# A change to a kernel

A Trainium2 kernel in raw Bass. Each change is traced through the code before it is run; then its result is given, and at the end why.

## The inputs

The reference program's inputs, by name, type and shape:

~~~text
x: float32 [128, 128, 256]
adj: int32 [128, 128, 128]
L0_gnn_weight: float32 [3, 256, 256]
L0_gnn_w_ih: float32 [768, 256]
L0_gnn_w_hh: float32 [768, 256]
L0_gnn_b_ih: float32 [768]
L0_gnn_b_hh: float32 [768]
L1_gnn_W: float32 [256, 256]
L1_gnn_a: float32 [1, 512]
~~~

## The kernel

This version passes the check below. Parts that the changes do not touch are left out, as marked.

~~~python
from contextlib import ExitStack
import concourse.bass as bass
from concourse import mybir
F32 = mybir.dt.float32
F32R = mybir.dt.float32r
F16 = mybir.dt.float16
I32 = mybir.dt.int32
ALU = mybir.AluOpType
ACT = mybir.ActivationFunctionType
AX_X = mybir.AxisListType.X
P = 128
D = 256
KC = D // P
GROUP = 4
T = GROUP * P
LAYERS = 3
GATES = 3 * KC
# ... lines 18 to 20 left out
HSCALE = 2048.0
STEPS = ("hn0", "r0", "in0", "z0", "hn1", "r1", "in1", "z1")
SIDE = {
# ... lines 24 to 65 left out
    (5, 2): [("neighbours", 0, 0, 0, 1), ("stats_gnn", 1, 1)],
    (5, 3): [("residual", 0, 1, 0)],
    (5, 4): [("first_transpose", 0, 1, 1), ("update", 1, 2, 0, 0)],
    (5, 5): [("neighbours", 0, 0, 1, 1), ("stats_att", 0, 0)],
# ... lines 70 to 78 stand in the diff
    return p * 4 + 2 * a + c + 1
def per_graph(p, a, b):
    return p * 8 + 4 * a + b + 1
def per_gate(p, a, layer, c):
    return p * 12 + 4 * layer + 2 * a + c + 1
def per_later_layer(p, a, layer, c):
    return p * 8 + 4 * (layer - 1) + 2 * a + c + 1
def per_load(p):
    return p * 16 + 16
def wait_reached(engine, semaphore, count):
    if not (isinstance(count, int) and count < 1):
        engine.wait_ge(semaphore, count)
def graph_blocks(nc, x, adj, weight, w_ih, w_hh, b_ih, b_hh, att_w, att_a, out):
    graphs = x.shape[0]
    pairs = graphs // (2 * GROUP)
    assert x.shape[1:] == (P, D) and weight.shape[0] == LAYERS and graphs == pairs * 2 * GROUP
    ctx = ExitStack()
    with ctx:
        def sb(name, shape, dtype):
            return ctx.enter_context(nc.sbuf_tensor(name, shape, dtype))
        def sem(name):
            return ctx.enter_context(nc.semaphore(name))
# ... lines 101 to 106 left out
        wa_lo = sb("wa_lo", [P, KC, D + 2], F32R)
        bih = sb("bih", [P, GATES], F32)
        bhh = sb("bhh", [P, GATES], F32)
        b_rz = sb("b_rz", [P, 4], F32)
# ... lines 111 to 116 stand in the diff
            raw_ih = tmp("raw_ih", [P, GATES, D])
            raw_hh = tmp("raw_hh", [P, GATES, D])
            raw_w = tmp("raw_w", [P, LAYERS, KC, D])
            raw_att = tmp("raw_att", [P, KC, D])
            att_col = tmp("att_col", [P, 2, KC])
# ... lines 122 to 134 stand in the diff
            fills += [("att", k, 0) for k in range(KC)]
            plain = len([f for f in fills if f[0] in ("ih", "w")])
            fills += [("wi", (layer, k), part) for layer in range(LAYERS) for k in range(KC) for part in range(2)]
            COLS = (slice(0, 2 * D), slice(2 * D, 3 * D))
            HALF = (slice(0, 3 * P), slice(3 * P, 6 * P))
# ... lines 140 to 169 stand in the diff
                            for j in range(3):
                                last = nc.tensor.transpose(bank[:, j * P:(j + 1) * P],
                                                           raw_ih[:, 3 * which + j, where * P:(where + 1) * P], ident[:])
                        elif what == "w":
                            for j in range(KC):
                                last = nc.tensor.transpose(bank[:, j * P:(j + 1) * P],
                                                           raw_w[:, where, j, which * P:(which + 1) * P], ident[:])
                        elif what == "hh":
                            for j in range(4 if which == 0 else 2):
                                last = nc.tensor.transpose(bank[:, j * P:(j + 1) * P],
                                                           raw_hh[:, 4 * which + j, where * P:(where + 1) * P], ident[:])
                        elif what == "att":
# ... lines 182 to 187 stand in the diff
                        else:
                            layer, k = where
                            cols = COLS[which]
                            pe.wait_ge(bank_read, plain)
                            for e in range(KC):
                                last = nc.tensor.matmul(bank[:, 0:cols.stop - cols.start],
# ... lines 194 to 204 left out
                def _(act):
                    for n, fill in enumerate(fills):
                        if fill[0] in ("ih", "w"):
                            continue
                        hi, _, scale = split_target(*fill)
# ... lines 210 to 215 stand in the diff
                        dve.wait_ge(bank_full, n + 1)
                        bank = banks[n % 4]
                        if what == "ih":
                            nc.vector.tensor_copy(ih_t[:, where, HALF[which]], bank[:, 0:3 * P]).then_inc(bank_read, 1)
                        elif what == "w":
                            nc.vector.tensor_copy(w_t[:, where, which, :], bank[:, 0:D]).then_inc(bank_read, 1)
                        else:
                            hi, lo, scale = split_target(what, where, which)
# ... lines 224 to 252 stand in the diff
        hn_b = [sb(f"hn_b{c}", [P, T], F32) for c in range(2)]
        tanh_r = [sb(f"tanh_r{c}", [P, T], F32) for c in range(2)]
        tanh_z = [sb(f"tanh_z{c}", [P, T], F32) for c in range(2)]
        n_pre = [sb(f"n_pre{c}", [P, T], F32) for c in range(2)]
# ... lines 257 to 259 left out
        prob = sb("prob", [P, GROUP, P], F32)
        pt_hi = sb("pt_hi", [P, GROUP, P], F32R)
        pt_lo = sb("pt_lo", [P, GROUP, P], F32R)
        row_max = sb("row_max", [P, GROUP], F32)
# ... lines 264 to 344 stand in the diff
                    sp.dma_start(dram_group(out_v, index), x_res[a][:]).then_inc(out_stored[a], 16)
                def load_att(p, a):
                    index = sp.snap(p * 2 + a)
                    wait_reached(sp, out_stored[a], per_load(p - 1))
                    sp.dma_start(x_res[a][:], dram_group(x_v, index)).then_inc(x_res_loaded[a], 16)
                    wait_reached(sp, mask_ready, per_group(p - 1, a))
                    sp.dma_start(adj_att[a][:], dram_group(adj_v, index)).then_inc(adj_att_loaded[a], 16)
# ... lines 352 to 364 stand in the diff
                pair(pairs - 1)
                for a in range(2):
                    store(pairs - 1, a)
                for a in range(2):
                    sp.wait_ge(out_stored[a], per_load(pairs - 1))
            @block.tensor
            def _(pe):
                def products(bank_ap, terms):
                    todo = [m for w_hi, w_lo, d_hi, d_lo in terms for m in ((w_hi, d_hi), (w_hi, d_lo), (w_lo, d_hi))]
                    for i, (w, d) in enumerate(todo):
                        last = nc.tensor.matmul(bank_ap, w, d, start=(i == 0), stop=(i == len(todo) - 1))
                    return last
                def gate(p, a, layer, name, c):
                    n = per_gate(p, a, layer, c)
                    row = {"hn": 4, "r": 0, "in": 4, "z": 2}[name] + c
                    cols = slice(row * P, (row + 1) * P)
                    from_h = [(wh_hi[:, k, cols], wh_lo[:, k, cols], ht_hi[layer % 2][a][:, k, :],
                               ht_lo[layer % 2][a][:, k, :]) for k in range(KC)]
                    from_nb = [(wi_hi[:, layer, k, cols], wi_lo[:, layer, k, cols], nb_hi[a][:, k, :],
                                nb_lo[a][:, k, :]) for k in range(KC)]
                    if name == "hn":
                        if c == 0 and layer == 0:
                            pe.wait_ge(first_ht_lo_ready, per_chunk(p, a, 1))
                        elif c == 0:
                            pe.wait_ge(ht_lo_ready, per_later_layer(p, a, layer, 1))
                        wait_reached(pe, hn_ready, n - 1)
                        products(hn_bank[:], from_h).then_inc(hn_done, 1)
                    elif name == "r":
                        wait_reached(pe, tanh_r_ready, n - 1)
                        if c == 0:
                            pe.wait_ge(nb_lo_ready, per_gate(p, a, layer, 1))
                        products(r_bank[:], from_h + from_nb).then_inc(r_done, 1)
                    elif name == "in":
                        wait_reached(pe, n_pre_ready, n - 1)
                        products(in_bank[:], from_nb).then_inc(in_done, 1)
                    else:
                        wait_reached(pe, tanh_z_ready, n - 1)
                        products(z_bank[:], from_h + from_nb).then_inc(z_done, 1)
# ... lines 403 to 442 left out
                def neighbours(p, a, layer, c):
# ... lines 444 to 447 left out
                    else:
                        pe.wait_ge(h_lo_ready, per_later_layer(p, a, layer, c))
                    wait_reached(pe, nb_lo_ready, n - 1)
                    for b in range(GROUP):
                        block_ap = nb_bank[:, b * P:(b + 1) * P]
                        nc.tensor.matmul(block_ap, h_hi[a][:, c, b, :], adj_s[a][:, b, :], start=True, stop=False)
                        last = nc.tensor.matmul(block_ap, h_lo[a][:, c, b, :], adj_s[a][:, b, :],
# ... lines 455 to 466 stand in the diff
                    pe.wait_ge(wh_lo_ready, per_graph(p, a, GROUP - 1))
                    wait_reached(pe, pt_lo_ready, per_group(p, a) - 1)
                    for b in range(GROUP):
                        last = nc.tensor.transpose(s_bank[:, b * P:(b + 1) * P],
                                                   s12[a][:, b, 1:2].broadcast_to([P, P]), ident[:])
                    last.then_inc(s2_done, 1)
                def probs_transpose(p, a):
                    pe.wait_ge(prob_ready, per_group(p, a))
                    for b in range(GROUP):
# ... lines 476 to 488 stand in the diff
                    "first_transpose": first_transpose, "transpose": transpose, "residual": residual,
                    "att_transpose": att_transpose, "neighbours": neighbours, "project": project, "scores": scores,
                    "probs_transpose": probs_transpose, "attend": attend})
            @block.scalar
            def _(act):
                def gate(p, a, layer, name, c):
                    n = per_gate(p, a, layer, c)
                    if name == "hn":
                        act.wait_ge(hn_done, n)
                        wait_reached(act, rn_ready, n - 2)
                        nc.scalar.activation(hn_b[c][:], hn_bank[:], ACT.Identity,
                                             bias=b_hn[:, c:c + 1]).then_inc(hn_ready, 1)
                    elif name == "r":
                        act.wait_ge(r_done, n)
                        wait_reached(act, rn_ready, n - 2)
                        nc.scalar.activation(tanh_r[c][:], r_bank[:], ACT.Tanh, bias=b_rz[:, c:c + 1],
                                             scale=0.5).then_inc(tanh_r_ready, 1)
                    elif name == "z":
                        act.wait_ge(n_pre_ready, n)
                        wait_reached(act, h_ready, n - 2)
                        nc.scalar.activation(n_out[c][:], n_pre[c][:], ACT.Tanh,
                                             bias=bih[:, 4 + c:5 + c]).then_inc(n_ready, 1)
                        act.wait_ge(z_done, n)
                        wait_reached(act, zdiff_ready, n - 2)
                        nc.scalar.activation(tanh_z[c][:], z_bank[:], ACT.Tanh, bias=b_rz[:, 2 + c:3 + c],
                                             scale=0.5).then_inc(tanh_z_ready, 1)
                def split_state(p, a, layer, c):
# ... lines 516 to 538 stand in the diff
                    norm("att", x_res[a], relu_att, relu_att_ready)
                def first_transpose(p, a, c):
                    act.wait_ge(first_t_done, per_chunk(p, a, c))
                    nc.scalar.activation(ht[a][:, c, :], t_bank[:], ACT.Copy)
                    nc.scalar.activation(ht_hi[0][a][:, c, :], t_bank[:], ACT.Copy).then_inc(first_ht_hi_ready, 1)
                def transpose(p, a, layer, c):
                    act.wait_ge(t_done, per_later_layer(p, a, layer, c))
                    nc.scalar.activation(h_hi[a][:, c].rearrange("p b t -> p (b t)"), t_bank[:], ACT.Copy,
                                         scale=HSCALE).then_inc(h_hi_ready, 1)
                def neighbours(p, a, layer, c):
                    act.wait_ge(nb_done, per_gate(p, a, layer, c))
                    nc.scalar.activation(nb_hi[a][:, c, :], nb_bank[:], ACT.Copy).then_inc(nb_hi_ready, 1)
                def att_transpose(p, a, c):
                    act.wait_ge(att_t_done, per_chunk(p, a, c))
                    wait_reached(act, wh_done, per_graph(p, a, 0) - 1)
# ... lines 554 to 560 stand in the diff
                    for b in range(GROUP):
                        last = nc.scalar.activation(prob[:, b, :], score[:, b, :], ACT.Exp,
                                                    bias=minus_max[:, b:b + 1], accum_out=row_sum[:, b:b + 1])
                    last.then_inc(prob_ready, 1)
                def probs_transpose(p, a):
                    act.wait_ge(probs_t_done, per_group(p, a))
# ... lines 567 to 573 stand in the diff
            @block.vector
            def _(dve):
                def low_part(lo, whole, hi, ready):
                    nc.vector.tensor_tensor(lo, whole, hi.bitcast(F32), ALU.subtract).then_inc(ready, 1)
                def gate(p, a, layer, name, c):
                    n = per_gate(p, a, layer, c)
                    if name == "r":
                        dve.wait_ge(hn_ready, n)
                        dve.wait_ge(tanh_r_ready, n)
                        wait_reached(dve, n_ready, n - 2)
                        nc.vector.scalar_tensor_tensor(n_pre[c][:], tanh_r[c][:], 1.0, hn_b[c][:], ALU.add,
                                                       ALU.mult).then_inc(rn_ready, 1)
                    elif name == "in":
                        dve.wait_ge(rn_ready, n)
                        dve.wait_ge(in_done, n)
                        nc.vector.tensor_tensor(n_pre[c][:], n_pre[c][:], in_bank[:], ALU.add).then_inc(n_pre_ready, 1)
                def update(p, a, layer, c):
# ... lines 591 to 596 left out
                    nc.vector.scalar_tensor_tensor(diff[c][:], tanh_z[c][:], 1.0, diff[c][:], ALU.add,
                                                   ALU.mult).then_inc(zdiff_ready, 1)
                    dve.wait_ge(zdiff_ready, n)
                    nc.vector.scalar_tensor_tensor(ht[a][:, c, :], diff[c][:], 0.5, n_out[c][:], ALU.mult,
                                                   ALU.add).then_inc(h_ready, 1)
                def split_state(p, a, layer, c):
# ... lines 603 to 626 stand in the diff
                    statistics("att", x_res[a])
                def first_transpose(p, a, c):
                    dve.wait_ge(first_ht_hi_ready, per_chunk(p, a, c))
                    low_part(ht_lo[0][a][:, c, :], t_bank[:], ht_hi[0][a][:, c, :], first_ht_lo_ready)
                def transpose(p, a, layer, c):
                    dve.wait_ge(h_hi_ready, per_later_layer(p, a, layer, c))
# ... lines 633 to 641 left out
                def neighbours(p, a, layer, c):
                    dve.wait_ge(nb_hi_ready, per_gate(p, a, layer, c))
                    low_part(nb_lo[a][:, c, :], nb_bank[:], nb_hi[a][:, c, :], nb_lo_ready)
                def att_transpose(p, a, c):
                    dve.wait_ge(ut_hi_ready, per_chunk(p, a, c))
# ... lines 647 to 654 stand in the diff
                    wait_reached(dve, probs_t_done, n - 1)
                    nc.vector.tensor_scalar(prob[:], adj_att[a][:], 0.0, MASKED, ALU.is_equal,
                                            ALU.mult).then_inc(mask_ready, 1)
# ... lines 658 to 681 left out
                             pt_hi[:].rearrange("p b t -> p (b t)"), pt_lo_ready)
                def attend(p, a, half):
                    dve.wait_ge(attend_done, per_chunk(p, a, half))
# ... lines 685 to 732 stand in the diff
    import numpy as _np
    import concourse.bacc as _bacc
    from concourse import mybir as _mybir
# ... lines 736 to 746 left out
~~~

## The check

Each version is built for the chip and then run in the instruction-level simulator with its race detector on. The run must end, and the outputs must be finite and agree with the reference within bounds. A version can fail by a data race, a semaphore race, a deadlock, NaN or inf, wrong values, a read of memory that it has not written, or a refusal by the build. The simulator fills memory that was never written with NaN and refuses most reads of bytes that still belong to an earlier tile.

## Change 1, to the kernel above

~~~diff
--- before.py
+++ after.py
@@ -70,9 +70,14 @@
     (5, 6): [("apply_gnn", 1, 1)],
     (5, 7): [("split_gnn", 1, 1), ("apply_att", 0, 0)],
 }
-PROLOGUE = [("stats_gnn", 0, 0), ("apply_gnn", 0, 0), ("split_gnn", 0, 0), ("first_transpose", 0, 0, 0),
-            ("first_transpose", 0, 1, 0), ("stats_gnn", 1, 0), ("neighbours", 0, 0, 0, 0), ("neighbours", 0, 0, 1, 0),
-            ("apply_gnn", 1, 0), ("split_gnn", 1, 0)]
+HEAD = [("first_transpose", 0, 0), ("neighbours", 0, 0, 0), ("stats_gnn", 1), ("first_transpose", 0, 1),
+        ("neighbours", 0, 0, 1), ("apply_gnn", 1), ("split_gnn", 1)]
+TAIL = [("residual", 1, 0), ("update", 1, 2, 1), ("residual", 1, 1), ("att_transpose", 0, 0), ("stats_att", 1),
+        ("att_transpose", 0, 1), ("project", 0, 0), ("project", 0, 1), ("project", 0, 2), ("project", 0, 3),
+        ("apply_att", 1), ("scores", 0), ("att_transpose", 1, 0), ("att_transpose", 1, 1), ("softmax", 0),
+        ("project", 1, 0), ("project", 1, 1), ("project", 1, 2), ("project", 1, 3),
+        ("probs_transpose", 0), ("scores", 1), ("softmax", 1), ("attend", 0, 0), ("attend", 0, 1), ("probs_transpose", 1),
+        ("attend", 1, 0), ("attend", 1, 1)]
 def per_group(p, a):
     return p * 2 + a + 1
 def per_chunk(p, a, c):
@@ -111,6 +116,99 @@
         b_hn = sb("b_hn", [P, KC], F32)
         consts = sb("consts", [P, 4, GROUP], F32)
         quarter, per_d, eps, minus_half = (consts[:, i, :] for i in range(4))
+        def both(name, shape, dtype):
+            return [sb(f"{name}{a}", shape, dtype) for a in range(2)]
+        x_in = both("x_in", [P, GROUP, D], F32)
+        adj_in = both("adj_in", [P, GROUP, P], I32)
+        adj_s = both("adj_s", [P, GROUP, P], F16)
+        h_hi = both("h_hi", [P, KC, GROUP, P], F16)
+        h_lo = both("h_lo", [P, KC, GROUP, P], F16)
+        relu_gnn = sb("relu_gnn", [P, GROUP, D], F32)
+        KINDS = ("gnn", "att")
+        stats = {k: sb(f"stats_{k}", [P, GROUP, 6], F32) for k in KINDS}
+        ln_all = {k: sb(f"ln_{k}", [P, 11, GROUP], F32) for k in KINDS}
+        ln = {k: [ln_all[k][:, i, :] for i in range(11)] for k in KINDS}
+        x_in_loaded = [sem(f"x_in_loaded{a}") for a in range(2)]
+        adj_in_loaded = [sem(f"adj_in_loaded{a}") for a in range(2)]
+        relu_gnn_ready, first_h_hi_ready = sem("relu_gnn_ready"), sem("first_h_hi_ready")
+        adj_s_ready, first_h_lo_ready = sem("adj_s_ready"), sem("first_h_lo_ready")
+        stats_ready = {k: sem(f"stats_{k}_ready") for k in KINDS}
+        ln_step = {k: sem(f"ln_step_{k}") for k in KINDS}
+        LN_STEPS = 10
+        nb_done, first_t_done = sem("nb_done"), sem("first_t_done")
+        x_v = x.rearrange("(n b) t d -> n t b d", b=GROUP)
+        out_v = out.rearrange("(n b) t d -> n t b d", b=GROUP)
+        adj_v = adj.rearrange("(n b) s t -> n s b t", b=GROUP)
+        def dram_group(view, index):
+            return view[bass.ds(index, 1)].rearrange("n t b d -> (n t) b d")
+        def exists(p):
+            return not isinstance(p, int) or 0 <= p < pairs
+        def load_gnn(sp, p, a):
+            index = sp.snap(p * 2 + a)
+            wait_reached(sp, relu_gnn_ready, per_group(p - 1, a))
+            sp.dma_start(x_in[a][:], dram_group(x_v, index)).then_inc(x_in_loaded[a], 16)
+            wait_reached(sp, adj_s_ready, per_group(p - 1, a))
+            sp.dma_start(adj_in[a][:], dram_group(adj_v, index)).then_inc(adj_in_loaded[a], 16)
+        def statistics(kind, source):
+            for b in range(GROUP):
+                last = nc.vector.bn_stats(stats[kind][:, b, :], source[:, b, :])
+            last.then_inc(stats_ready[kind], 1)
+        def stats_gnn(dve, p, a):
+            dve.wait_ge(x_in_loaded[a], per_load(p))
+            wait_reached(dve, ln_step["gnn"], (per_group(p, a) - 1) * LN_STEPS)
+            statistics("gnn", x_in[a])
+            dve.wait_ge(adj_in_loaded[a], per_load(p))
+            wait_reached(dve, nb_done, per_gate(p - 1, a, 2, 1))
+            nc.vector.tensor_scalar(adj_s[a][:], adj_in[a][:], 0.0, 1.0 / HSCALE, ALU.not_equal,
+                                    ALU.mult).then_inc(adj_s_ready, 1)
+        def split_gnn(dve, p, a):
+            dve.wait_ge(first_h_hi_ready, per_group(p, a))
+            for c in range(KC):
+                last = nc.vector.scalar_tensor_tensor(h_lo[a][:, c], relu_gnn[:, :, c * P:(c + 1) * P], HSCALE,
+                                                      h_hi[a][:, c], ALU.mult, ALU.subtract)
+            last.then_inc(first_h_lo_ready, 1)
+        def norm(kind, source, target, ready):
+            rstd, shift = ln[kind][7], ln[kind][9]
+            for b in range(GROUP):
+                last = nc.scalar.activation(target[:, b, :], source[:, b, :], ACT.Relu,
+                                            bias=shift[:, b:b + 1], scale=rstd[:, b:b + 1])
+            last.then_inc(ready, 1)
+        def apply_gnn(act, p, a):
+            wait_reached(act, first_t_done, per_chunk(p, a, 0) - 1)
+            wait_reached(act, first_h_lo_ready, per_group(p, a) - 1)
+            act.wait_ge(ln_step["gnn"], per_group(p, a) * LN_STEPS)
+            norm("gnn", x_in[a], relu_gnn, relu_gnn_ready)
+            wait_reached(act, nb_done, per_gate(p - 1, a, 2, 1))
+            act.wait_ge(relu_gnn_ready, per_group(p, a))
+            for c in range(KC):
+                last = nc.scalar.activation(h_hi[a][:, c], relu_gnn[:, :, c * P:(c + 1) * P], ACT.Copy,
+                                            scale=HSCALE)
+            last.then_inc(first_h_hi_ready, 1)
+        def norm_factors(pool, kind, p, a, last_read):
+            base = (per_group(p, a) - 1) * LN_STEPS
+            st = stats[kind]
+            total, gap, m2, gap2, gap2_4, m2_d, var, rstd, scaled, shift, var_eps = ln[kind]
+            step = ln_step[kind]
+            pool.wait_ge(stats_ready[kind], per_group(p, a))
+            wait_reached(pool, last_read, per_group(p, a) - 1)
+            nc.gpsimd.tensor_tensor(total, st[:, :, 1], st[:, :, 4], ALU.add).then_inc(step, 1)
+            nc.gpsimd.tensor_tensor(gap, st[:, :, 1], st[:, :, 4], ALU.subtract).then_inc(step, 1)
+            nc.gpsimd.tensor_tensor(m2, st[:, :, 2], st[:, :, 5], ALU.add).then_inc(step, 1)
+            pool.wait_ge(step, base + 2)
+            nc.gpsimd.tensor_tensor(scaled, total, minus_half, ALU.mult)
+            nc.gpsimd.tensor_tensor(gap2, gap, gap, ALU.mult).then_inc(step, 1)
+            pool.wait_ge(step, base + 3)
+            nc.gpsimd.tensor_tensor(m2_d, m2, per_d, ALU.mult).then_inc(step, 1)
+            pool.wait_ge(step, base + 4)
+            nc.gpsimd.tensor_tensor(gap2_4, gap2, quarter, ALU.mult).then_inc(step, 1)
+            pool.wait_ge(step, base + 6)
+            nc.gpsimd.tensor_tensor(var, gap2_4, m2_d, ALU.add).then_inc(step, 1)
+            pool.wait_ge(step, base + 7)
+            nc.gpsimd.tensor_tensor(var_eps, var, eps, ALU.add).then_inc(step, 1)
+            pool.wait_ge(step, base + 8)
+            nc.gpsimd.tensor_tensor(rstd, var_eps, minus_half, ALU.pow).then_inc(step, 1)
+            pool.wait_ge(step, base + 9)
+            nc.gpsimd.tensor_tensor(shift, scaled, rstd, ALU.mult).then_inc(step, 1)
         with ExitStack() as setup:
             def tmp(name, shape, dtype=F32):
                 return setup.enter_context(nc.sbuf_tensor(name, shape, dtype))
@@ -122,13 +220,13 @@
             ih_t = tmp("ih_t", [P, KC, 3 * D])
             w_t = tmp("w_t", [P, LAYERS, KC, D])
             banks = [setup.enter_context(nc.psum_tensor(f"setup_bank{i}", [P, 512], F32)) for i in range(4)]
-            loaded = setup.enter_context(nc.semaphore("loaded"))
+            LOADS = ("ih", "w", "hh", "att", "col", "bih", "bhh")
+            loaded = {what: setup.enter_context(nc.semaphore(f"{what}_loaded")) for what in LOADS}
             ident_ready = setup.enter_context(nc.semaphore("ident_ready"))
             bank_full = setup.enter_context(nc.semaphore("bank_full"))
             hi_ready = setup.enter_context(nc.semaphore("hi_ready"))
             bank_read = setup.enter_context(nc.semaphore("bank_read"))
             bias_step = setup.enter_context(nc.semaphore("bias_step"))
-            LOADS = 7
             fills = [("ih", k, half) for k in range(KC) for half in range(2)]
             fills += [("w", layer, k) for layer in range(LAYERS) for k in range(KC)]
             fills += [("hh", k, part) for k in range(KC) for part in range(2)]
@@ -140,30 +238,34 @@
             with nc.Block() as block:
                 @block.sync
                 def _(sp):
-                    sp.dma_start(raw_ih[:], w_ih.rearrange("(c p) e -> p c e", p=P)).then_inc(loaded, 16)
-                    sp.dma_start(raw_w[:], weight.rearrange("l (c p) e -> p l c e", p=P)).then_inc(loaded, 16)
-                    sp.dma_start(raw_hh[:], w_hh.rearrange("(c p) e -> p c e", p=P)).then_inc(loaded, 16)
-                    sp.dma_start(raw_att[:], att_w.rearrange("(c p) f -> p c f", p=P)).then_inc(loaded, 16)
+                    sp.dma_start(raw_ih[:], w_ih.rearrange("(c p) e -> p c e", p=P)).then_inc(loaded["ih"], 16)
+                    sp.dma_start(raw_w[:], weight.rearrange("l (c p) e -> p l c e", p=P)).then_inc(loaded["w"], 16)
+                    sp.dma_start(raw_hh[:], w_hh.rearrange("(c p) e -> p c e", p=P)).then_inc(loaded["hh"], 16)
+                    sp.dma_start(raw_att[:], att_w.rearrange("(c p) f -> p c f", p=P)).then_inc(loaded["att"], 16)
+                    load_gnn(sp, 0, 0)
                     with nc.allow_non_contiguous_dma(reason="small vectors, once"):
-                        sp.dma_start(att_col[:], att_a.rearrange("o (w k p) -> p (o w) k", w=2, p=P)).then_inc(loaded, 16)
-                        sp.dma_start(bih[:], b_ih.rearrange("(c p) -> p c", p=P)).then_inc(loaded, 16)
-                        sp.dma_start(bhh[:], b_hh.rearrange("(c p) -> p c", p=P)).then_inc(loaded, 16)
+                        sp.dma_start(att_col[:], att_a.rearrange("o (w k p) -> p (o w) k", w=2, p=P)).then_inc(loaded["col"], 16)
+                        sp.dma_start(bih[:], b_ih.rearrange("(c p) -> p c", p=P)).then_inc(loaded["bih"], 16)
+                        sp.dma_start(bhh[:], b_hh.rearrange("(c p) -> p c", p=P)).then_inc(loaded["bhh"], 16)
+                    load_gnn(sp, 0, 1)
                 @block.gpsimd
                 def _(pool):
                     nc.gpsimd.memset(ident[:], 0.0).then_inc(ident_ready, 1)
                     nc.gpsimd.memset(quarter, 0.25)
                     nc.gpsimd.memset(per_d, 1.0 / D)
                     nc.gpsimd.memset(eps, EPS)
-                    nc.gpsimd.memset(minus_half, -0.5)
-                    pool.wait_ge(ident_ready, 1)
+                    nc.gpsimd.memset(minus_half, -0.5).then_inc(ident_ready, 1)
+                    pool.wait_ge(ident_ready, 2)
                     nc.gpsimd.affine_select(out=ident[:], in_=ident[:], compare_op=ALU.not_equal, fill=1.0, base=0,
                                             pattern=[[-1, P]], channel_multiplier=1).then_inc(ident_ready, 1)
+                    norm_factors(pool, "gnn", 0, 0, relu_gnn_ready)
                 @block.tensor
                 def _(pe):
-                    pe.wait_ge(ident_ready, 2)
-                    pe.wait_ge(loaded, 16 * LOADS)
+                    pe.wait_ge(ident_ready, 3)
                     for n, (what, where, which) in enumerate(fills):
                         bank = banks[n % 4]
+                        if what in loaded:
+                            pe.wait_ge(loaded[what], 16)
                         if n >= 4:
                             pe.wait_ge(bank_read, n - 3)
                         if what == "ih":
@@ -182,6 +284,7 @@
                             for j in range(KC):
                                 last = nc.tensor.transpose(bank[:, j * P:(j + 1) * P],
                                                            raw_att[:, j, where * P:(where + 1) * P], ident[:])
+                            pe.wait_ge(loaded["col"], 16)
                             for j in range(KC):
                                 last = nc.tensor.matmul(bank[:, D:D + 2], raw_att[:, j, where * P:(where + 1) * P],
                                                         att_col[:, :, j], start=(j == 0), stop=(j == KC - 1))
@@ -210,6 +313,8 @@
                         act.wait_ge(bank_full, n + 1)
                         nc.scalar.activation(hi, banks[n % 4][:, 0:hi.shape[-1]], ACT.Copy,
                                              scale=scale).then_inc(hi_ready, 1)
+                        if n == plain + 11:
+                            apply_gnn(act, 0, 0)
                 @block.vector
                 def _(dve):
                     for n, (what, where, which) in enumerate(fills):
@@ -224,29 +329,27 @@
                             dve.wait_ge(hi_ready, n - plain + 1)
                             nc.vector.scalar_tensor_tensor(lo, bank[:, 0:lo.shape[-1]], scale, hi.bitcast(F32),
                                                            ALU.mult, ALU.subtract).then_inc(bank_read, 1)
+                        if n == plain + 7:
+                            stats_gnn(dve, 0, 0)
+                        if n == plain + 12:
+                            split_gnn(dve, 0, 0)
+                    for what in ("bih", "bhh"):
+                        dve.wait_ge(loaded[what], 16)
                     nc.vector.tensor_tensor(b_rz[:], bih[:, 0:4], bhh[:, 0:4], ALU.add).then_inc(bias_step, 1)
                     dve.wait_ge(bias_step, 1)
                     nc.vector.tensor_scalar(b_rz[:], b_rz[:], 0.5, None, ALU.mult)
                     nc.vector.tensor_scalar(b_hn[:], bhh[:, 4:6], 0.5, None, ALU.mult)
-        def both(name, shape, dtype):
-            return [sb(f"{name}{a}", shape, dtype) for a in range(2)]
-        x_in = both("x_in", [P, GROUP, D], F32)
         x_res = both("x_res", [P, GROUP, D], F32)
-        adj_in = both("adj_in", [P, GROUP, P], I32)
         adj_att = both("adj_att", [P, GROUP, P], I32)
-        adj_s = both("adj_s", [P, GROUP, P], F16)
         ht = both("ht", [P, KC, T], F32)
         ht_hi = [both(f"ht_hi{q}_", [P, KC, T], F32R) for q in range(2)]
         ht_lo = [both(f"ht_lo{q}_", [P, KC, T], F32R) for q in range(2)]
-        h_hi = both("h_hi", [P, KC, GROUP, P], F16)
-        h_lo = both("h_lo", [P, KC, GROUP, P], F16)
         nb_hi = both("nb_hi", [P, KC, T], F32R)
         nb_lo = both("nb_lo", [P, KC, T], F32R)
         wh_out_hi = both("wh_out_hi", [P, GROUP, D], F32R)
         wh_out_lo = both("wh_out_lo", [P, GROUP, D], F32R)
         s12 = both("s12", [P, GROUP, 2], F32)
         row_scale = both("row_scale", [P, GROUP], F32)
-        relu_gnn = sb("relu_gnn", [P, GROUP, D], F32)
         relu_att = sb("relu_att", [P, GROUP, D], F32)
         ut_hi = sb("ut_hi", [P, KC, T], F32R)
         ut_lo = sb("ut_lo", [P, KC, T], F32R)
@@ -264,81 +367,61 @@
         minus_max = sb("minus_max", [P, GROUP], F32)
         row_sum = sb("row_sum", [P, GROUP], F32)
         row_inv = sb("row_inv", [P, GROUP], F32)
-        KINDS = ("gnn", "att")
-        stats = {k: sb(f"stats_{k}", [P, GROUP, 6], F32) for k in KINDS}
-        ln_all = {k: sb(f"ln_{k}", [P, 11, GROUP], F32) for k in KINDS}
-        ln = {k: [ln_all[k][:, i, :] for i in range(11)] for k in KINDS}
         def bank(name):
             return ctx.enter_context(nc.psum_tensor(name, [P, 512], F32))
         hn_bank, r_bank, in_bank, z_bank = bank("hn_bank"), bank("r_bank"), bank("in_bank"), bank("z_bank")
         nb_bank, t_bank, w_bank, s_bank = bank("nb_bank"), bank("t_bank"), bank("w_bank"), bank("s_bank")
-        x_in_loaded = [sem(f"x_in_loaded{a}") for a in range(2)]
-        adj_in_loaded = [sem(f"adj_in_loaded{a}") for a in range(2)]
+        def project_bank(p, b):
+            return (w_bank, hn_bank, r_bank, in_bank)[b] if isinstance(p, int) and p == pairs - 1 else w_bank
+        def attend_bank(p, half):
+            return (z_bank, nb_bank)[half] if isinstance(p, int) and p == pairs - 1 else w_bank
         x_res_loaded = [sem(f"x_res_loaded{a}") for a in range(2)]
         adj_att_loaded = [sem(f"adj_att_loaded{a}") for a in range(2)]
         out_stored = [sem(f"out_stored{a}") for a in range(2)]
         hn_done, r_done, in_done, z_done = sem("hn_done"), sem("r_done"), sem("in_done"), sem("z_done")
-        nb_done = sem("nb_done")
-        first_t_done, t_done, res_t_done, att_t_done = (sem("first_t_done"), sem("t_done"), sem("res_t_done"),
-                                                        sem("att_t_done"))
+        t_done, res_t_done, att_t_done = sem("t_done"), sem("res_t_done"), sem("att_t_done")
         wh_done, s2_done, probs_t_done, attend_done = (sem("wh_done"), sem("s2_done"), sem("probs_t_done"),
                                                        sem("attend_done"))
         hn_ready, tanh_r_ready, n_ready, tanh_z_ready = (sem("hn_ready"), sem("tanh_r_ready"), sem("n_ready"),
                                                          sem("tanh_z_ready"))
         ht_hi_ready, first_ht_hi_ready = sem("ht_hi_ready"), sem("first_ht_hi_ready")
-        h_hi_ready, first_h_hi_ready = sem("h_hi_ready"), sem("first_h_hi_ready")
+        h_hi_ready = sem("h_hi_ready")
         nb_hi_ready = sem("nb_hi_ready")
-        relu_gnn_ready, relu_att_ready = sem("relu_gnn_ready"), sem("relu_att_ready")
+        relu_att_ready = sem("relu_att_ready")
         ut_hi_ready, wh_hi_ready, prob_ready, pt_hi_ready = (sem("ut_hi_ready"), sem("wh_hi_ready"),
                                                              sem("prob_ready"), sem("pt_hi_ready"))
         rn_ready, n_pre_ready, diff_ready, zdiff_ready, h_ready = (sem("rn_ready"), sem("n_pre_ready"),
                                                                    sem("diff_ready"), sem("zdiff_ready"),
                                                                    sem("h_ready"))
         ht_lo_ready, first_ht_lo_ready = sem("ht_lo_ready"), sem("first_ht_lo_ready")
-        h_lo_ready, first_h_lo_ready = sem("h_lo_ready"), sem("first_h_lo_ready")
-        nb_lo_ready, adj_s_ready, x1_ready = sem("nb_lo_ready"), sem("adj_s_ready"), sem("x1_ready")
-        stats_ready = {k: sem(f"stats_{k}_ready") for k in KINDS}
+        h_lo_ready = sem("h_lo_ready")
+        nb_lo_ready, x1_ready = sem("nb_lo_ready"), sem("x1_ready")
         ut_lo_ready, wh_lo_ready, pt_lo_ready = sem("ut_lo_ready"), sem("wh_lo_ready"), sem("pt_lo_ready")
         mask_ready, sum_ready, leaky_ready, masked_ready, max_ready, minus_max_ready = (
             sem("mask_ready"), sem("sum_ready"), sem("leaky_ready"), sem("masked_ready"), sem("max_ready"),
             sem("minus_max_ready"))
         inv_ready, row_scale_ready, out_ready = sem("inv_ready"), sem("row_scale_ready"), sem("out_ready")
-        ln_step = {k: sem(f"ln_step_{k}") for k in KINDS}
-        LN_STEPS = 10
-        shift_ready = ln_step
-        x_v = x.rearrange("(n b) t d -> n t b d", b=GROUP)
-        out_v = out.rearrange("(n b) t d -> n t b d", b=GROUP)
-        adj_v = adj.rearrange("(n b) s t -> n s b t", b=GROUP)
-        def dram_group(view, index):
-            return view[bass.ds(index, 1)].rearrange("n t b d -> (n t) b d")
-        def exists(p):
-            return not isinstance(p, int) or 0 <= p < pairs
         def slots(p, gate, side):
             for slot in range(2 * LAYERS):
                 for step in range(len(STEPS)):
-                    if exists(p):
-                        gate(p, slot % 2, slot // 2, STEPS[step][:-1], step // 4)
+                    gate(p, slot % 2, slot // 2, STEPS[step][:-1], step // 4)
                     for stage, *which, offset in SIDE.get((slot, step), ()):
-                        if stage in side and exists(p + offset) and (exists(p) or offset < 0):
+                        if stage in side and exists(p + offset):
                             side[stage](p + offset, *which)
         def all_pairs(engine, gate, side):
-            for stage, *which, _ in PROLOGUE:
+            for stage, *which in HEAD:
                 if stage in side:
                     side[stage](0, *which)
             slots(0, gate, side)
             with engine.Fori(1, pairs - 1) as p:
                 slots(p, gate, side)
             slots(pairs - 1, gate, side)
-            slots(pairs, gate, side)
+            for stage, *which in TAIL:
+                if stage in side:
+                    side[stage](pairs - 1, *which)
         with nc.Block() as block:
             @block.sync
             def _(sp):
-                def load_gnn(p, a):
-                    index = sp.snap(p * 2 + a)
-                    wait_reached(sp, relu_gnn_ready, per_group(p - 1, a))
-                    sp.dma_start(x_in[a][:], dram_group(x_v, index)).then_inc(x_in_loaded[a], 16)
-                    wait_reached(sp, adj_s_ready, per_group(p - 1, a))
-                    sp.dma_start(adj_in[a][:], dram_group(adj_v, index)).then_inc(adj_in_loaded[a], 16)
                 def store(p, a):
                     index = sp.snap(p * 2 + a)
                     sp.wait_ge(out_ready, per_chunk(p, a, 1))
@@ -352,13 +435,11 @@
                 def pair(p):
                     for a in range(2):
                         if exists(p + 1):
-                            load_gnn(p + 1, a)
+                            load_gnn(sp, p + 1, a)
                     for a in range(2):
                         if exists(p - 1):
                             store(p - 1, a)
                         load_att(p, a)
-                load_gnn(0, 0)
-                load_gnn(0, 1)
                 pair(0)
                 with sp.Fori(1, pairs - 1) as p:
                     pair(p)
@@ -455,12 +536,18 @@
                                                 start=False, stop=True)
                     last.then_inc(nb_done, 1)
                 def project(p, a, b):
+                    n = per_graph(p, a, b)
                     pe.wait_ge(ut_lo_ready, per_chunk(p, a, 1))
-                    wait_reached(pe, wh_lo_ready, per_graph(p, a, b) - 1)
+                    last_pair = project_bank(p, 1) is not w_bank
+                    wait_reached(pe, wh_lo_ready, n - 4 if last_pair else n - 1)
                     if a == 0 and b == 0:
                         wait_reached(pe, out_ready, per_chunk(p - 1, 1, 1))
+                    if last_pair and a == 0 and b == 0:
+                        pe.wait_ge(hn_ready, per_gate(p, 1, LAYERS - 1, 1))
+                        pe.wait_ge(tanh_r_ready, per_gate(p, 1, LAYERS - 1, 1))
+                        pe.wait_ge(n_pre_ready, per_gate(p, 1, LAYERS - 1, 1))
                     nodes = slice(b * P, (b + 1) * P)
-                    products(w_bank[:, 0:D + 2],
+                    products(project_bank(p, b)[:, 0:D + 2],
                              [(ut_hi[:, k, nodes], ut_lo[:, k, nodes], wa_hi[:, k, :], wa_lo[:, k, :])
                               for k in range(KC)]).then_inc(wh_done, 1)
                 def scores(p, a):
@@ -476,13 +563,20 @@
                         last = nc.tensor.transpose(s_bank[:, b * P:(b + 1) * P], prob[:, b, :], ident[:])
                     last.then_inc(probs_t_done, 1)
                 def attend(p, a, half):
+                    n = per_chunk(p, a, half)
                     pe.wait_ge(pt_lo_ready, per_group(p, a))
-                    wait_reached(pe, out_ready, per_chunk(p, a, half) - 1)
+                    pe.wait_ge(wh_lo_ready, per_graph(p, a, GROUP - 1))
+                    last_pair = attend_bank(p, half) is not w_bank
+                    if last_pair and a == 0:
+                        pe.wait_ge(tanh_z_ready, per_gate(p, 1, LAYERS - 1, 1))
+                        pe.wait_ge(nb_lo_ready, per_gate(p, 1, LAYERS - 1, 1))
+                    else:
+                        wait_reached(pe, out_ready, n - 2 if last_pair else n - 1)
                     if a == 0 and half == 0:
                         pe.wait_ge(wh_lo_ready, per_graph(p, 1, GROUP - 1))
                     for i in range(2):
                         b = 2 * half + i
-                        last = products(w_bank[:, i * D:(i + 1) * D],
+                        last = products(attend_bank(p, half)[:, i * D:(i + 1) * D],
                                         [(pt_hi[:, b, :], pt_lo[:, b, :], wh_out_hi[a][:, b, :], wh_out_lo[a][:, b, :])])
                     last.then_inc(attend_done, 1)
                 all_pairs(pe, gate, {
@@ -516,23 +610,6 @@
                     act.wait_ge(h_ready, per_gate(p, a, layer - 1, c))
                     nc.scalar.activation(ht_hi[layer % 2][a][:, c, :], ht[a][:, c, :],
                                          ACT.Copy).then_inc(ht_hi_ready, 1)
-                def norm(kind, source, target, ready):
-                    rstd, shift = ln[kind][7], ln[kind][9]
-                    for b in range(GROUP):
-                        last = nc.scalar.activation(target[:, b, :], source[:, b, :], ACT.Relu,
-                                                    bias=shift[:, b:b + 1], scale=rstd[:, b:b + 1])
-                    last.then_inc(ready, 1)
-                def apply_gnn(p, a):
-                    wait_reached(act, first_t_done, per_chunk(p, a, 0) - 1)
-                    wait_reached(act, first_h_lo_ready, per_group(p, a) - 1)
-                    act.wait_ge(ln_step["gnn"], per_group(p, a) * LN_STEPS)
-                    norm("gnn", x_in[a], relu_gnn, relu_gnn_ready)
-                    wait_reached(act, nb_done, per_gate(p - 1, a, 2, 1))
-                    act.wait_ge(relu_gnn_ready, per_group(p, a))
-                    for c in range(KC):
-                        last = nc.scalar.activation(h_hi[a][:, c], relu_gnn[:, :, c * P:(c + 1) * P], ACT.Copy,
-                                                    scale=HSCALE)
-                    last.then_inc(first_h_hi_ready, 1)
                 def apply_att(p, a):
                     wait_reached(act, att_t_done, per_chunk(p, a, 0) - 1)
                     act.wait_ge(ln_step["att"], per_group(p, a) * LN_STEPS)
@@ -554,7 +631,7 @@
                     nc.scalar.activation(ut_hi[:, c, :], t_bank[:], ACT.Copy).then_inc(ut_hi_ready, 1)
                 def project(p, a, b):
                     act.wait_ge(wh_done, per_graph(p, a, b))
-                    nc.scalar.activation(wh_out_hi[a][:, b, :], w_bank[:, 0:D], ACT.Copy).then_inc(wh_hi_ready, 1)
+                    nc.scalar.activation(wh_out_hi[a][:, b, :], project_bank(p, b)[:, 0:D], ACT.Copy).then_inc(wh_hi_ready, 1)
                 def softmax(p, a):
                     act.wait_ge(minus_max_ready, per_group(p, a))
                     wait_reached(act, probs_t_done, per_group(p, a) - 1)
@@ -567,7 +644,7 @@
                     nc.scalar.activation(pt_hi[:].rearrange("p b t -> p (b t)"), s_bank[:],
                                          ACT.Copy).then_inc(pt_hi_ready, 1)
                 all_pairs(act, gate, {
-                    "apply_gnn": apply_gnn, "apply_att": apply_att, "split_state": split_state,
+                    "apply_gnn": lambda p, a: apply_gnn(act, p, a), "apply_att": apply_att, "split_state": split_state,
                     "first_transpose": first_transpose, "transpose": transpose, "att_transpose": att_transpose,
                     "neighbours": neighbours, "project": project, "softmax": softmax,
                     "probs_transpose": probs_transpose})
@@ -603,24 +680,6 @@
                     q = layer % 2
                     dve.wait_ge(ht_hi_ready, per_later_layer(p, a, layer, c))
                     low_part(ht_lo[q][a][:, c, :], ht[a][:, c, :], ht_hi[q][a][:, c, :], ht_lo_ready)
-                def statistics(kind, source):
-                    for b in range(GROUP):
-                        last = nc.vector.bn_stats(stats[kind][:, b, :], source[:, b, :])
-                    last.then_inc(stats_ready[kind], 1)
-                def stats_gnn(p, a):
-                    dve.wait_ge(x_in_loaded[a], per_load(p))
-                    wait_reached(dve, ln_step["gnn"], (per_group(p, a) - 1) * LN_STEPS)
-                    statistics("gnn", x_in[a])
-                    dve.wait_ge(adj_in_loaded[a], per_load(p))
-                    wait_reached(dve, nb_done, per_gate(p - 1, a, 2, 1))
-                    nc.vector.tensor_scalar(adj_s[a][:], adj_in[a][:], 0.0, 1.0 / HSCALE, ALU.not_equal,
-                                            ALU.mult).then_inc(adj_s_ready, 1)
-                def split_gnn(p, a):
-                    dve.wait_ge(first_h_hi_ready, per_group(p, a))
-                    for c in range(KC):
-                        last = nc.vector.scalar_tensor_tensor(h_lo[a][:, c], relu_gnn[:, :, c * P:(c + 1) * P], HSCALE,
-                                                              h_hi[a][:, c], ALU.mult, ALU.subtract)
-                    last.then_inc(first_h_lo_ready, 1)
                 def stats_att(p, a):
                     dve.wait_ge(x1_ready, per_chunk(p, a, 1))
                     wait_reached(dve, ln_step["att"], (per_group(p, a) - 1) * LN_STEPS)
@@ -647,8 +706,8 @@
                     low_part(ut_lo[:, c, :], t_bank[:], ut_hi[:, c, :], ut_lo_ready)
                 def project(p, a, b):
                     dve.wait_ge(wh_hi_ready, per_graph(p, a, b))
-                    nc.vector.tensor_copy(s12[a][:, b, :], w_bank[:, D:D + 2])
-                    low_part(wh_out_lo[a][:, b, :], w_bank[:, 0:D], wh_out_hi[a][:, b, :], wh_lo_ready)
+                    nc.vector.tensor_copy(s12[a][:, b, :], project_bank(p, b)[:, D:D + 2])
+                    low_part(wh_out_lo[a][:, b, :], project_bank(p, b)[:, 0:D], wh_out_hi[a][:, b, :], wh_lo_ready)
                 def scores(p, a):
                     n = per_group(p, a)
                     dve.wait_ge(adj_att_loaded[a], per_load(p))
@@ -685,48 +744,22 @@
                     dve.wait_ge(row_scale_ready, per_group(p, a))
                     for i in range(2):
                         b = 2 * half + i
-                        last = nc.vector.scalar_tensor_tensor(x_res[a][:, b, :], w_bank[:, i * D:(i + 1) * D],
+                        last = nc.vector.scalar_tensor_tensor(x_res[a][:, b, :], attend_bank(p, half)[:, i * D:(i + 1) * D],
                                                               row_scale[a][:, b:b + 1], x_res[a][:, b, :], ALU.mult,
                                                               ALU.add)
                     last.then_inc(out_ready, 1)
                 all_pairs(dve, gate, {
-                    "stats_gnn": stats_gnn, "split_gnn": split_gnn, "stats_att": stats_att,
+                    "stats_gnn": lambda p, a: stats_gnn(dve, p, a), "split_gnn": lambda p, a: split_gnn(dve, p, a),
+                    "stats_att": stats_att,
                     "update": update, "split_state": split_state, "first_transpose": first_transpose,
                     "transpose": transpose, "residual": residual, "att_transpose": att_transpose,
                     "neighbours": neighbours, "project": project, "scores": scores,
                     "probs_transpose": probs_transpose, "attend": attend})
             @block.gpsimd
             def _(pool):
-                def norm(kind, p, a, last_read, last_count):
-                    base = (per_group(p, a) - 1) * LN_STEPS
-                    st = stats[kind]
-                    total, gap, m2, gap2, gap2_4, m2_d, var, rstd, scaled, shift, var_eps = ln[kind]
-                    step = ln_step[kind]
-                    pool.wait_ge(stats_ready[kind], per_group(p, a))
-                    wait_reached(pool, last_read, last_count)
-                    nc.gpsimd.tensor_tensor(total, st[:, :, 1], st[:, :, 4], ALU.add).then_inc(step, 1)
-                    nc.gpsimd.tensor_tensor(gap, st[:, :, 1], st[:, :, 4], ALU.subtract).then_inc(step, 1)
-                    nc.gpsimd.tensor_tensor(m2, st[:, :, 2], st[:, :, 5], ALU.add).then_inc(step, 1)
-                    pool.wait_ge(step, base + 2)
-                    nc.gpsimd.tensor_tensor(scaled, total, minus_half, ALU.mult)
-                    nc.gpsimd.tensor_tensor(gap2, gap, gap, ALU.mult).then_inc(step, 1)
-                    pool.wait_ge(step, base + 3)
-                    nc.gpsimd.tensor_tensor(m2_d, m2, per_d, ALU.mult).then_inc(step, 1)
-                    pool.wait_ge(step, base + 4)
-                    nc.gpsimd.tensor_tensor(gap2_4, gap2, quarter, ALU.mult).then_inc(step, 1)
-                    pool.wait_ge(step, base + 6)
-                    nc.gpsimd.tensor_tensor(var, gap2_4, m2_d, ALU.add).then_inc(step, 1)
-                    pool.wait_ge(step, base + 7)
-                    nc.gpsimd.tensor_tensor(var_eps, var, eps, ALU.add).then_inc(step, 1)
-                    pool.wait_ge(step, base + 8)
-                    nc.gpsimd.tensor_tensor(rstd, var_eps, minus_half, ALU.pow).then_inc(step, 1)
-                    pool.wait_ge(step, base + 9)
-                    nc.gpsimd.tensor_tensor(shift, scaled, rstd, ALU.mult).then_inc(step, 1)
-                def stats_gnn(p, a):
-                    norm("gnn", p, a, relu_gnn_ready, per_group(p, a) - 1)
-                def stats_att(p, a):
-                    norm("att", p, a, relu_att_ready, per_group(p, a) - 1)
-                all_pairs(pool, lambda *step: None, {"stats_gnn": stats_gnn, "stats_att": stats_att})
+                all_pairs(pool, lambda *step: None, {
+                    "stats_gnn": lambda p, a: norm_factors(pool, "gnn", p, a, relu_gnn_ready),
+                    "stats_att": lambda p, a: norm_factors(pool, "att", p, a, relu_att_ready)})
 _INS = ["x", "adj", "L0_gnn_weight", "L0_gnn_w_ih", "L0_gnn_w_hh", "L0_gnn_b_ih", "L0_gnn_b_hh", "L1_gnn_W",
         "L1_gnn_a"]
 def kernel(**inputs):
~~~

### Trace

1. The hunks, in order.
 - HEAD and TAIL replace PROLOGUE, and p=0 loses its first stats/apply/split from the list.
 - x_in, adj_in, adj_s, h_hi, h_lo, relu_gnn, stats, ln and their semaphores move ahead of setup. load_gnn, stats_gnn, split_gnn, norm, apply_gnn and norm_factors become shared functions.
 - `loaded` becomes seven semaphores.
 - The setup queues gain load_gnn 0/1 (SP), norm_factors (Pool), apply_gnn after fill plain+11 (Act), and stats_gnn and split_gnn after plain+7 and plain+12 (DVE). ident_ready now goes to 3.
 - project_bank and attend_bank send the last pair to w/hn/r/in and z/nb banks.
 - slots drops its tests of `exists(p)`, and slots(pairs) becomes TAIL. project and attend gain waits. Pool's norm becomes norm_factors.

2. Space. The moved buffers existed in the main phase before, so the main-phase total is unchanged. In setup they add 8+4+2+4+4+4 = 26 KiB plus small statistics beside about 32 KiB of temporaries. After setup those temporaries give way to x_res, ht and the rest, as before. PSUM still holds four banks in setup and eight later. Seven load semaphores are below the 256 on the core, of which some are reserved.

3. Fill numbers. ih takes 0-3, w 4-9 (plain = 10), hh 10-13, att 14-15, wi 16-27. The hooks fall at n = 17, 21 and 22, all inside the non-plain range that both Act and DVE walk, so each runs exactly once.

4. Can the hooks deadlock? DVE after 17 needs x_in_loaded[0] and adj_in_loaded[0] at 16. Those DMAs wait on per_group(-1,0) = -1, which is skipped. DVE increments stats_ready to 1, and Pool waits for 1 with the last_read count at 0. Act runs up to fill 21, whose PE fill needs bank_read 18, given by DVE at n=17 before the hook. Act then waits ln_step 10 from Pool. DVE's n=22 needs hi_ready 13, which Act gives after apply_gnn; split then waits first_h_hi_ready 1, already given. No edge goes back: no cycle.

5. ln_step count: total, gap, m2 make 3; gap2 4; m2_d 5; gap2_4 6; var 7; var_eps 8; rstd 9; shift 10. That equals LN_STEPS. `scaled` has no increment but precedes gap2 on Pool; the Trainium skill calls each Q7 strict FIFO, and shift waits for base+9.

6. Are the constants ready for norm_factors in the same block? quarter, per_d and eps carry no increment, but `memset(minus_half, -0.5).then_inc(ident_ready, 1)` is the last memset, and `pool.wait_ge(ident_ready, 2)` follows. Completion needs all eight cores, each of which did the earlier memsets first. affine_select makes 3, and PE waits 3. Closed.

7. Per-load waits. PE waits on ih, w, hh and att through `if what in loaded`; wi is not a key and uses ih_t/w_t behind bank_read 10. att_col is read only after `loaded["col"]`. DVE waits bih and bhh before b_rz and b_hn. Every load semaphore is waited for before setup closes, so no late increment of one remains. The x_in[1] load may still fly past the block, but its buffer and semaphore persist, and stats_gnn(0,1) waits on it.

8. HEAD order. Does apply_gnn(0,1) overwrite relu_gnn too early? It waits first_t_done per_chunk(0,1,0)-1 = 2 and first_h_lo_ready 1, so both PE transposes and the DVE split are done. stats_gnn(0,1) waits ln_step 10 before rewriting stats; Pool waits relu_gnn_ready 1 before rewriting ln. neighbours c=1 waits nb_lo_ready 1, given by DVE's neighbours c=0, which precedes stats_gnn(1) on its queue. The PE waits inside first_transpose stand in lines left out; both transposes keep their order.

9. slots. With symbolic p, exists is true and p runs 1..pairs-2, so p+1 stays legal. At 0 an offset of -1 is dropped; at pairs-1 an offset of +1 is. Does TAIL hold every late stage? It has residual 1 (two), update c=1, stats/apply_att 1, four att_transposes, eight projects, two each of scores, softmax and probs_transpose, and four attends. The visible offset-0 entries supply residual(0,1), update(1,2,0), stats_att 0 and apply_att 0. Part of SIDE is left out, but the per-pair family is complete.

10. project in the last pair, p. For a=0 the order is w, hn, r, in. Before the first, PE waits hn_ready, tanh_r_ready and n_pre_ready at per_gate(p,1,2,1) = 12p+12, the last readers of hn, r and in banks (Act, Act, DVE). w_bank's last reader is attend of p-1, covered by out_ready per_chunk(p-1,1,1). For a=1, b=0: n-4 = 8p+1, DVE's low_part of the same bank. Act read that bank earlier because DVE waited wh_hi_ready; the s12 copy precedes low_part on the strict-FIFO DVE. Act on bank b+1 and DVE on bank b never share one. Stages of pair pairs-2 run inside slots(pairs-1) still get w_bank on all three engines.

11. attend in the last pair. For a=0, z_bank's reader is tanh_z (12p+12) and nb_bank's is nb_lo_ready (12p+12); both are waited for. For a=1, n-2 equals per_chunk(p,0,half), the DVE read of that same bank. DVE and PE choose the bank with the same p and index. The output width of 512 fp32 fits one bank, and project needs 258.

12. TAIL hazards. scores 1 precedes attend 0: PE waits pt_lo_ready 2p+1, so s_bank has been drained after probs_transpose 0. DVE rewrites prob after probs_t_done 2p+1, which follows softmax 0, so minus_max is also free. pt_hi for a=1 is written after probs_t_done 2p+2; PE's matmuls complete in order, so attend 0 is over by then. ut_hi for a=1 waits wh_done 8p+4, after project(0,3). apply_att 1 waits att_t_done 4p+2, after both transposes of a=0. att_transpose's own PE wait on t_bank stands in lines left out.

13. Is there a cycle in TAIL? PE, Act, DVE and Pool follow one list, and each item needs earlier items only: softmax 0 needs scores 0; probs_transpose 0 needs softmax 0; attend 0 needs project(1,3), which precedes it. Act performs att_transpose 1 before softmax 0, and its PE side comes before probs_transpose. No cycle is found.

14. Names. `shift_ready` is dropped and no printed line uses it; norm and statistics remain visible to apply_att and stats_att. load_gnn receives sp everywhere.

15. Weighing: no printed line yields a fault. The riskiest new access is PE writing hn, r and in banks for project; the three 12p+12 waits close it for a=0, and `n - 4` for a=1. The residue is the left-out t_bank waits under the new TAIL order. The forecast is a pass.

Verdict before the run: it passes the check (chance of passing: 84 in 100).

### Result

The version passed the check.

## Why change 1 passed

A near version deadlocked:

~~~text
DeadlockException: Deadlock detected!
simulate(): machine quiescent with 23 timeline(s) still parked — deadlock:
  core 0 I-3190: parked on SemWait { wait: SyncWait { sync_type: semaphore, id: 168, ant_name: Some("pt_lo_ready"), wait_mode: sem_ge_imm, wait_value: Some(31), wait_reg: None }, receive_overhead_ns: 29 }
  core 0 I-4212: parked on SemWait { wait: SyncWait { sync_type: semaphore, id: 141, ant_name: Some("probs_t_done"), wait_mode: sem_ge_imm, wait_value: Some(31), wait_reg: None }, receive_overhead_ns: 8 }
[cut]
~~~

From that version to this one:

~~~diff
--- before.py
+++ after.py
@@ -76,6 +76,6 @@
         ("att_transpose", 0, 1), ("project", 0, 0), ("project", 0, 1), ("project", 0, 2), ("project", 0, 3),
         ("apply_att", 1), ("scores", 0), ("att_transpose", 1, 0), ("att_transpose", 1, 1), ("softmax", 0),
-        ("project", 1, 0), ("project", 1, 1), ("project", 1, 2), ("project", 1, 3), ("scores", 1),
-        ("probs_transpose", 0), ("softmax", 1), ("attend", 0, 0), ("attend", 0, 1), ("probs_transpose", 1),
+        ("project", 1, 0), ("project", 1, 1), ("project", 1, 2), ("project", 1, 3),
+        ("probs_transpose", 0), ("scores", 1), ("softmax", 1), ("attend", 0, 0), ("attend", 0, 1), ("probs_transpose", 1),
         ("attend", 1, 0), ("attend", 1, 1)]
 def per_group(p, a):
~~~

The new end of the kernel, `TAIL`, is one list that the PE, Act, DVE and Pool queues follow; SP has its own order. The easiest break is a stage placed before one that it waits for. PE's `scores`, after its wait on `wh_lo_ready`, has `wait_reached(pe, pt_lo_ready, per_group(p, a) - 1)`. For a=1 that is 2p+1, the count that `probs_transpose` of a=0 raises through `low_part`, after PE's own transposes. The order `("probs_transpose", 0), ("scores", 1)` keeps the producer ahead on PE.

The near version had `("scores", 1)` first. Its message shows a wait on `pt_lo_ready` at 31, which gives p=15, a=1. PE stood in `scores` 1, so it never reached the transposes of `probs_transpose` 0 behind it; without them neither `probs_t_done` nor `pt_lo_ready` could reach 31. The second parked wait, `probs_t_done` at 31, is likely DVE's `wait_reached(dve, probs_t_done, n - 1)` in `scores` 1 or Act's wait in `probs_transpose` 0; the message names no engine.

The rule comes from the code: an in-order queue that waits for a count needing its own later instruction never moves. The message confirms it.

On a chip. No chip run of this version is shown, and a pass in the simulator leaves that open.

The trace in hindsight. The forecast was right. Steps 12 and 13 decided it together: step 12 quotes the wait "PE waits pt_lo_ready 2p+1" and ties it to `probs_transpose` 0, and step 13 says that each item needs earlier items only. Step 13's examples leave out the pair that mattered, `scores` 1 after `probs_transpose` 0, and step 15 called the `project` banks the riskiest access instead.

The recounted numbers hold: 26 KiB moved, plain = 10, 12p+12, 8p+1, 4p+2.

Step 9's "the per-pair family is complete" and the `t_bank` waits of steps 8 and 12 rested on left-out lines. The pass settles those doubts for the simulator only.

To carry over. When stages are reordered in one list that several in-order queues follow, check for each wait that the stage raising its count stands earlier in the list, above all where the waiting queue must itself issue the producer.
